# A change to a kernel

A Trainium2 kernel in raw Bass. Each change is traced through the code before it is run; then its result is given, and at the end why.

## The inputs

The reference program's inputs, by name, type and shape:

~~~text
x: float32 [2, 1024, 256]
ctx_768: float32 [2, 154, 192]
L0_attn_Wq: float32 [256, 256]
L0_attn_bq: float32 [256]
L0_attn_Wk: float32 [256, 256]
L0_attn_bk: float32 [256]
L0_attn_Wv: float32 [256, 256]
L0_attn_bv: float32 [256]
L0_attn_Wf: float32 [256, 256]
L0_attn_bf: float32 [256]
L0_xattn_Wq: float32 [256, 256]
L0_xattn_bq: float32 [256]
L0_xattn_Wk: float32 [192, 256]
L0_xattn_bk: float32 [256]
L0_xattn_Wv: float32 [192, 256]
L0_xattn_bv: float32 [256]
L0_xattn_Wo: float32 [256, 256]
L0_xattn_bo: float32 [256]
L0_ffn_router_w: float32 [256, 8]
L0_ffn_w1: float32 [8, 256, 704]
L0_ffn_v1: float32 [8, 256, 704]
L0_ffn_w2: float32 [8, 704, 256]
L0_ffn_bias: float32 [256]
L1_attn_W_qkv: float32 [256, 768]
L1_attn_b_qkv: float32 [768]
L1_attn_W_out: float32 [256, 256]
L1_attn_b_out: float32 [256]
L1_xattn_wq: float32 [256, 256]
L1_xattn_bq: float32 [256]
L1_xattn_wk: float32 [192, 256]
L1_xattn_bk: float32 [256]
L1_xattn_wv: float32 [192, 256]
L1_xattn_bv: float32 [256]
L1_xattn_wo: float32 [256, 256]
L1_xattn_bo: float32 [256]
L1_ffn_g1: float32 [256]
L1_ffn_Wq: float32 [256, 256]
L1_ffn_Wdkv: float32 [256, 128]
L1_ffn_Wuk: float32 [128, 256]
L1_ffn_Wuv: float32 [128, 256]
L1_ffn_Wo: float32 [256, 256]
L1_ffn_g2: float32 [256]
L1_ffn_gate_w: float32 [256, 8]
L1_ffn_w1: float32 [8, 256, 512]
L1_ffn_w2: float32 [8, 512, 256]
~~~

## The kernel

This version passes the check below. Parts that the changes do not touch are left out, as marked.

~~~python
from contextlib import ExitStack
import numpy as np
import concourse.bass as bass
from concourse import mybir
F32 = mybir.dt.float32
BF16 = mybir.dt.bfloat16
I32 = mybir.dt.int32
U32 = mybir.dt.uint32
ACT = mybir.ActivationFunctionType
ALU = mybir.AluOpType
AX = mybir.AxisListType
ds = bass.ds
# ... lines 13 to 34 left out
def wait(eng, sem, value, start=0):
# ... lines 36 to 41 left out
def attention_steps(mode, keys):
    steps = []
    for qh in range(2):
        blocks = range(-(-keys // P))
        if mode == "bwd":
            blocks = [b for b in reversed(blocks) if b >= 4 * qh]
        elif mode in ("fwd", "causal"):
# ... lines 49 to 59 left out
def path_lengths(tasks):
    users, kinds, tail = {key: [] for key in tasks}, {}, {}
    for key, (eng, us, lag, needs) in tasks.items():
        for x in needs:
            if x in tasks:
                users[x].append((key, tasks[x][2]))
        same = kinds.setdefault(key[0], [])
        if same:
            users[key[0], same[-1]].append((key, 0.0))
        same.append(key[1])
    def tail_of(key):
        if key not in tail:
            tail[key] = tasks[key][1] + max([lag + tail_of(x) for x, lag in users[key]], default=tasks[key][2])
        return tail[key]
    for key in tasks:
        tail_of(key)
    for key in (("ahead", 0), ("esplit", 0), ("eload", 0)):
        if key in tail:
            tail[key] += 1000.0
    return tail
def order_by(tasks, rank):
    kinds = {}
    for kind, n in tasks:
        kinds.setdefault(kind, []).append(n)
    needs = {key: [x for x in tasks[key][3] if x in tasks] for key in tasks}
    place, free, end, order = {kind: 0 for kind in kinds}, {}, {}, {}
    for _ in range(len(tasks)):
        ready = []
        for kind, numbers in kinds.items():
            if place[kind] < len(numbers):
                key = (kind, numbers[place[kind]])
                if all(x in end for x in needs[key]):
                    eng = tasks[key][0]
                    ready.append((max([free.get(eng, 0.0)] + [end[x] for x in needs[key]]), eng, key))
        first = min(ready)
        start, eng, key = max([x for x in ready if x[1] == first[1] and x[0] <= first[0] + 0.1],
                              key=lambda x: rank[x[2]])
        free[eng] = start + tasks[key][1]
        end[key] = free[eng] + tasks[key][2]
        order.setdefault(eng, []).append(key)
        place[key[0]] += 1
    return order, max([us for eng, us in free.items() if eng != "SP"] + [end.get(("eload", 0), 0.0) - 2.0])
def list_order(tasks):
# ... lines 103 to 106 left out
    for turn in range(150):
        shift = dict(zip(kinds, draw.uniform(-8.0, 8.0, len(kinds))))
        other = {key: (rank if turn % 2 else tail)[key] + shift[key[0]] + draw.uniform(-0.5, 0.5) for key in tasks}
# ... lines 110 to 113 left out
def best_plan(attention, turns, **ranges):
    draw = np.random.RandomState(1)
    best = None
    for turn in range(turns):
        attention.choice = {key: draw.uniform(lo, hi) if turn else first for key, (first, lo, hi) in ranges.items()}
        attention.shake = draw if turn % 2 else None
        attention.plan()
        if best is None or attention.est < best[0]:
# ... lines 122 to 144 left out
class SelfAttention:
    def __init__(self, name, modes, alibi, q_scr, k_scr, n_early=None):
# ... lines 147 to 170 left out
        self.moved_early = self.n_early == len(self.units[0])
# ... lines 172 to 188 left out
    def plan(self):
        score = [sum(0.03 + max(0.05, w / 2400) + (0.06 if diag is not None else 0) for _ in range(HG))
# ... lines 191 to 211 left out
        self.early = [("A", 0, n) for n in range(self.n_early)] + ([("MT", 0)] if self.moved_early else [])
# ... lines 213 to 216 left out
        n_mx, moved = self.n_early, int(self.moved_early)
# ... lines 218 to 312 left out
class CrossAttention:
    def __init__(self, name, clip, q_scr, n):
# ... lines 315 to 319 left out
        self.moved_early = True
# ... lines 321 to 327 left out
    def plan(self):
# ... lines 329 to 361 left out
        while n_st < nj * np_ or n_mx < 4 * nj or n_pv < 2 * nj or moves:
# ... lines 363 to 375 left out
            if n_pv < 2 * nj:
# ... lines 377 to 384 left out
                elif self.clip and waiting and not ready:
                    clip_until(exps[waiting[0]])
                    continue
# ... lines 388 to 441 left out
def build_decoder(nc, a, out):
    stack = ExitStack()
    with stack:
# ... lines 445 to 449 left out
        def sem(name):
            if name not in sems:
                sems[name] = stack.enter_context(nc.semaphore(name))
            return sems[name]
# ... lines 454 to 656 left out
        def token_stage(name, wn, source, norm, rms, outs, w, x_out=True, h_rows=None, final=False,
                        early_sp=None, following=None, between_sp=None, next_weights=True, layer=None):
            def t(n):
                return sem(f"tok_{n}")
            def out_sem(place):
                return sem(f"{name}_out{place}")
            wo = w.get("wo")
# ... lines 664 to 666 left out
            for both in ((0, 1), (2, 3)):
# ... lines 668 to 676 left out
                if following and both[0] == 0:
# ... lines 678 to 684 left out
            nqk = len(qk_no)
# ... lines 686 to 690 left out
            def make_plan():
                tasks = {}
                def task(eng, kind, n, us, lag, *needs):
                    tasks[kind, n] = (eng, us, lag, needs)
                normed = "norm" if rms is None else "rms"
                if layer is not None:
                    task("SP", "cload", 0, 5.0, 5.0, ("load", 5))
                for p in range(n_pairs if has_in else 0):
                    if source == "proj":
                        task("PE", "prj", p, 1.75, 0.2, ("add", p - 4))
                    else:
                        task("SP", "load", p, 1.0, 2.8 + 1.4 * p if p < 4 else 5.0, ("add", p - 4), ("sum", p - 4))
                    if final and p % 2:
                        task("ACT", "diag", p, 0.9, 0.15)
                        task("PE", "sum", p, 2.6, 0.2, ("diag", p), ("load", p))
                        task("DVE", "moments", p, 1.25, 0.15, ("sum", p))
                    else:
                        task("DVE", "add", p, 0.75 if source == "proj" else 1.9, 0.15, ("prj", p), ("load", p),
# ... lines 709 to 717 left out
                    if rms is not None:
# ... lines 719 to 729 left out
                    if final:
                        task("SP", "final", p, 0.5, 2.0, ("norm", p))
                for u, (kind, o, f, part, half) in enumerate(units):
# ... lines 733 to 735 left out
                    task("PE", "unit", u, {"klat": 0.9, "vlat": 0.9, "logits": 0.95}.get(kind, 1.75), 0.2, *needs)
# ... lines 737 to 739 left out
                    elif u in qk_no:
                        before = [v for v, n in qk_no.items() if n == qk_no[u] - NPLACE]
                        task("ACT", "first", u, 0.7, 0.15, ("unit", u), *[("store", v) for v in before])
                        task("DVE", "evict", u, 0.8, 0.15, ("first", u), *[("third", v) for v in before])
                        task("ACT", "second", u, 0.63, 0.15, ("evict", u))
                        task("POOL", "third", u, 1.17, 0.2, ("second", u))
                        task("SP", "store", u, 0.9, 3.0, ("third", u))
                    elif kind == "logits":
                        task("ACT", "flat", u, 0.65, 0.15, ("unit", u), ("turn", u - 2))
                        task("PE", "turn", u, 0.5, 0.2, ("flat", u))
                        task("DVE", "evict", u, 0.25, 0.15, ("turn", u))
                    else:
                        task("DVE", "evict", u, 0.8, 0.15, ("unit", u))
                if following:
                    crossed = following.keys < S
                    task("SP", "ahead", 0, 1.6 if crossed else 5.5, 3.5, *[("store", v) for v in needed[0]])
                    if crossed:
                        task("SP", "ahead2", 0, 1.6, 3.0, ("ahead", 0), *[("store", v) for v in needed[1]])
                    free = ("prj", n_pairs - 1), ("add", n_pairs - 1), *context_ends(layer)
                    task("POOL", "eclear", 0, 0.4, 0.2)
                    for n, (us, us_dve) in enumerate(following.early_costs()):
                        task("PE", "early", n, us, 0.2, ("ahead", 0), ("eclear", 0), ("etake", n - 2), *free)
                        task("DVE", "etake", n, us_dve, 0.15, ("early", n))
                    if following.moved_early:
# ... lines 764 to 770 stand in the diff
            def ring(p):
                return slice(2 * (p % 4), 2 * (p % 4) + 2)
            def on_pe(p):
                return final and p % 2 == 1
            def summed(eng, p):
                if final:
                    eng.wait_ge(t("prj_ps" if on_pe(p) else "r"), p // 2 + 1)
                else:
                    eng.wait_ge(t("r"), p + 1)
            def row_of(u):
                if on_pe(u // 2):
                    return bank[u // 4][:, (u % 2) * D:(u % 2) * D + D]
                return r_tok[:, u % TPB, :]
            def tiles(p):
                return slice(2 * p, 2 * p + 2)
            def h_row(u):
                return h_rows[:, u % h_rows.shape[1], :]
            def tr_row(u):
                return x_tok[:, u, :] if rms is None else h_row(u)
            def stored(n):
                return 32 * (n // NPLACE)
# ... lines 792 to 801 stand in the diff
                    sp.dma_start(rows.rearrange("(k r) t -> r k t", k=3),
                                 places[j * 64:j * 64 + 64, n % NPLACE, :, :]).then_inc(out_sem(n % NPLACE), 16)
            def load_rows(sp, p):
                if p >= 4:
                    summed(sp, p - 4)
                for k in range(2):
                    sp.dma_start(gathered[:, k, ring(p), :],
                                 y_rows[1 + k * T + 256 * p:1 + k * T + 256 * p + 256, :]
                                 .rearrange("(t p) d -> p t d", p=P)).then_inc(t(f"rows{p % 4}"), 16)
            def store_rows(act, p):
                rows = x_tok if rms is None else h_rows
                act.wait_ge(t("xs" if rms is None else "h"), 2 * p + 2)
                act.dma_start(x_rows[256 * p:256 * p + 256, :].rearrange("(t p) d -> p t d", p=P), rows[:, tiles(p), :])\
                    .then_inc(sem(f"{name}_rows_out"), 16)
            def store_out(sp, p):
                sp.wait_ge(t("xs"), 2 * p + 2)
                sp.dma_start(out[p // 4, p % 4 * 256:p % 4 * 256 + 256, :].rearrange("(t p) d -> p t d", p=P),
                             x_tok[:, tiles(p), :]).then_inc(t("out"), 16)
            def sp_prog(sp):
                if wn is not None and source == "proj" and next_weights:
                    load_weights(sp, wn + 1)
# ... lines 823 to 828 stand in the diff
                            load_weights(sp, wn + 1)
                    elif kind == "final":
                        store_out(sp, n)
                    elif kind == "store":
                        store_unit(sp, n)
                    elif kind == "ahead":
                        half_stored(sp, 0)
                        load_first(sp, following)
# ... lines 837 to 848 stand in the diff
                for u in needed[f]:
                    sp.wait_ge(out_sem(qk_no[u] % NPLACE), 32 * (qk_no[u] // NPLACE + 1))
            def all_stored(eng):
                for place in range(NPLACE if nqk else 0):
                    eng.wait_ge(out_sem(place), stored(nqk))
# ... lines 854 to 859 stand in the diff
                        between_sp(sp, p)
            def pool_third(pool, u):
                n = qk_no[u]
                s = n % NPLACE
                pool.wait_ge(t("second"), n + 1)
                nc.gpsimd.tensor_tensor(places[:, s, 2, :], rest[:, s, :], places[:, s, 1, :],
                                        ALU.subtract).then_inc(t("third"), 1)
            def pool_norm(pool, p):
                hold(pool, t("mv"), 2 * p + 2, t("held_pool"))
                nc.gpsimd.tensor_scalar(rstd[:, 0, ring(p)], mv[:, 0, ring(p), 1], 1e-5, None, ALU.add)\
                    .then_inc(t("pool_n"), 1)
                pool.wait_ge(t("pool_n"), 2 * p + 1)
                nc.gpsimd.tensor_tensor(rstd[:, 0, ring(p)], rstd[:, 0, ring(p)], halves[:, 0:2], ALU.pow)\
                    .then_inc(t("pool_n"), 1)
            def pool_rms(pool, p):
                sl, base = ring(p), 4 * p
                pool.wait_ge(t("mv2"), 2 * p + 2)
                nc.gpsimd.tensor_tensor(rstd[:, 1, sl], mv[:, 1, sl, 0], mv[:, 1, sl, 0], ALU.mult)\
                    .then_inc(t("pool_r"), 1)
                pool.wait_ge(t("pool_r"), base + 1)
                nc.gpsimd.tensor_tensor(rstd[:, 1, sl], rstd[:, 1, sl], mv[:, 1, sl, 1], ALU.add)\
                    .then_inc(t("pool_r"), 1)
# ... lines 882 to 891 left out
            def pool_prog(pool):
                for kind, n in plan.get("POOL", []):
                    if kind == "third":
# ... lines 895 to 907 left out
                    elif kind == "esplit":
                        following.maxima.pool_split(pool, 0)
                if any(kind == "more" for kind, n in plan.get("POOL", [])):
# ... lines 911 to 934 left out
            def act_first(act, u):
# ... lines 936 to 940 left out
                if kind == "qk" and o[2] is not None:
# ... lines 942 to 960 left out
            def act_prog(act):
                if source == "comb":
                    nc.scalar.activation(idle_col, eps_col[:, 0:1], ACT.Sqrt).then_inc(t("table"), 1)
                if wn is not None:
                    weights_ready(act, wn)
                for kind, n in plan.get("ACT", []):
                    if kind == "keep":
                        store_rows(act, n)
                    elif kind == "root":
                        act_root(act, n)
                    elif kind == "norm":
                        act_norm(act, n)
                    elif kind == "diag":
                        act_diag(act, n)
                    elif kind == "xts":
                        act_xts(act, n)
                    elif kind == "flat":
                        act_flat(act, n)
                    elif kind == "latent":
                        act_latent(act, n)
                    elif kind == "first":
                        act_first(act, n)
                    elif kind == "second":
                        act_second(act, n)
                    elif kind == "cfirst":
# ... lines 986 to 991 stand in the diff
            def pe_sum(pe, p):
                pe.wait_ge(t("diag"), p // 2 + 1)
                pe.wait_ge(t(f"rows{p % 4}"), 32 * (p // 4 + 1))
                for u in (2 * p, 2 * p + 1):
                    nc.tensor.matmul(row_of(u), ident, x_tok[:, u, :], start=True, stop=False)
                    for k in range(2):
                        last = nc.tensor.matmul(row_of(u), diag_of(u, k), gathered[:, k, u % TPB, :],
                                                start=False, stop=(k == 1))
                last.then_inc(t("prj_ps"), 1)
            def pe_prj(pe, p):
                wait(pe, t("r"), p - 3)
                for u in (2 * p, 2 * p + 1):
                    for c in range(DC):
                        last = nc.tensor.matmul(bank[p % 4][:, (u % 2) * D:(u % 2) * D + D], att_all[:, c, u * P:u * P + P],
                                                wo[:, c, :], start=(c == 0), stop=(c == DC - 1))
                last.then_inc(t("prj_ps"), 1)
            def pe_trx(pe, p):
                pe.wait_ge(t("xs" if rms is None else "h"), 2 * p + 2)
                wait(pe, t("xts"), p - 1)
                for u in (2 * p, 2 * p + 1):
                    for c in range(DC):
# ... lines 1013 to 1058 left out
            def banks_free(pe):
# ... lines 1060 to 1062 left out
                if layer is not None:
                    context.banks_free(pe, layer)
            def pe_prog(pe):
                if wn is not None:
                    weights_ready(pe, wn)
                for kind, n in plan.get("PE", []):
# ... lines 1069 to 1082 left out
                    elif kind == "early":
                        if n == 0:
                            banks_free(pe)
                        following.maxima.pe(pe, 0, n)
                    elif kind == "emove":
                        following.maxima.pe_move(pe, 0)
# ... lines 1089 to 1110 left out
            def dve_moments(dve, p, n, src, ready, value, done):
                if ready is None:
# ... lines 1113 to 1141 left out
            def dve_unit(dve, u):
# ... lines 1143 to 1148 left out
                elif kind in ("qk", "klat"):
# ... lines 1150 to 1153 left out
                    wait(dve, t("third"), n + 1 - NPLACE)
                    bias = o[2] if kind == "qk" else None
                    if bias is None:
# ... lines 1157 to 1181 left out
            def dve_prog(dve):
                if wn is not None:
                    weights_ready(dve, wn)
                for kind, n in plan.get("DVE", []):
# ... lines 1186 to 1190 left out
                    elif kind == "moments":
                        dve_moments(dve, n, 1, rows, t("r"), n + 1, "mv2")
                    elif kind == "shift":
                        dve_shift(dve, n)
                    elif kind == "norm":
                        dve_norm(dve, n)
                    elif kind == "again":
                        dve_moments(dve, n, 1, [x_tok[:, u, :] for u in (2 * n, 2 * n + 1)], t("xs"), 2 * n + 2, "mv2")
                    elif kind == "rms":
                        dve_rms(dve, n)
                    elif kind == "evict":
                        dve_unit(dve, n)
                    elif kind == "cclear":
                        context.dve_clear(dve, layer)
                    elif kind == "cbias":
                        context.dve_bias(dve, n)
                    elif kind == "crest":
                        context.dve_rest(dve, n)
                    elif kind == "cmove":
                        context.dve_values(dve, n)
                    elif kind == "etake":
# ... lines 1212 to 1219 stand in the diff
        def load_context_rows(sp):
            ct = ats.rearrange("p t d -> p (t d)")[:, 0:2 * NB * SC].rearrange("p (c t) -> p c t", c=2)
            for c, n in enumerate((P, CW - P)):
                sp.dma_start(ct[0:n, c, :], a["ctxT"][c * P:c * P + n, :]).then_inc(sem("ctx_in"), 16)
        def context_ends(layer):
            return () if layer is None else (("cmove", 4 * layer + 3), ("cbias", 2 * layer + 1))
        class ContextPart:
            def __init__(self, wn):
                self.wn = wn
                self.ct = ats.rearrange("p t d -> p (t d)")[:, 0:2 * NB * SC].rearrange("p (c t) -> p c t", c=2)
                self.vx = o_flat.rearrange("p (l g b n w) -> p l g b n w", l=2, g=4, b=NB, n=2)
                self.rows = (P, CW - P)
                self.n_tok = NB * SC
                self.kunits = [(l, f) for l in range(2) for f in range(2)]
                self.vunits = [(l, b, kb) for l in range(2) for b in range(NB) for kb in range(2)]
            def t(self, n):
                return sem(f"ctx_{n}")
            def tasks(self, task, layer):
                task("POOL", "czero", 0, 2.2, 0.2)
                task("DVE", "cclear", 0, 1.5, 0.15, ("czero", 0))
                for n in (2 * layer, 2 * layer + 1):
# ... lines 1241 to 1246 left out
                    task("SP", "cstore", n, 1.8, 3.0, ("cthird", n))
# ... lines 1248 to 1251 left out
            def load(self, sp, layer):
                load_context_rows(sp)
                if layer == 0:
                    load_weights(sp, self.wn)
                else:
                    for dst, src in ctx1_loads:
                        sp.dma_start(dst, src, allow_slow_non_contiguous=True).then_inc(sem(f"weights{self.wn}"), 16)
            def weights_there(self, eng, layer):
                eng.wait_ge(sem(f"weights{self.wn}"), 16 * (len(wdefs[self.wn]) + layer * len(ctx1_loads)))
            def store(self, sp, n):
                t, (l, f) = self.t, self.kunits[n]
                sp.wait_ge(t("third"), n + 1)
# ... lines 1264 to 1323 left out
            def pool_third(self, pool, n):
                t, s = self.t, n % 2
                pool.wait_ge(t("second"), n + 1)
                nc.gpsimd.tensor_tensor(parts[:, s, 2, 0:self.n_tok], u_f[:, s, 0:self.n_tok],
                                        parts[:, s, 1, 0:self.n_tok], ALU.subtract).then_inc(t("third"), 1)
# ... lines 1329 to 1337 left out
            def dve_bias(self, dve, n):
# ... lines 1339 to 1341 left out
                wait(dve, t("third"), n - 1)
# ... lines 1343 to 1390 left out
        class SelfMaxima:
            def __init__(self, at):
# ... lines 1393 to 1396 left out
                self.first_added = next((e[1:] for e in at.events if e[0] == "A" and at.adds(*e[1:])), None)
                assert not any(at.adds(0, n) for n in range(len(at.units[0])))
            def t(self, n):
                return sem(f"att_{n}")
            def region(self, turn):
                return psum[:, 1024 * (turn % 2):1024 * (turn % 2) + 1024]
            def load(self, sp, j):
                at, t = self.at, self.t
                g, qh = at.jobs[j]
                sp.wait_ge(t("m_parts"), j + 1)
                for n in range(3):
                    sp.dma_start(stk[g % 3][0][at.mrow + n:at.mrow + n + 1, qh, :, :]
                                 .rearrange("o h (b q) -> o (h b) q", q=P),
                                 m_parts2[j % 2][0:16, n, :]).then_inc(t(f"mld{j % 2}"), 16)
            def pe(self, pe, j, n):
# ... lines 1412 to 1423 left out
                dcol = {"fwd": width - P, "causal": width - P, "bwd": 0}.get(mode)
                pitch = {4: max(P, width if width in (P, 2 * P) else P), 2: 512, 1: 1024}[len(heads)]
                for n_h, h in enumerate(heads):
                    base = n_h * pitch
                    for lo in range(0, width, 512):
                        hi = min(width, lo + 512)
                        masked = on_pe and dcol is not None and lo <= dcol < hi
# ... lines 1431 to 1490 left out
        class CrossMaxima:
            def __init__(self, at):
                self.at = at
            def t(self, n):
                return sem(f"att_{n}")
            def region(self, turn):
                return psum[:, 1024 * (turn % 2):1024 * (turn % 2) + 1024]
            def load(self, sp, j):
                at, t = self.at, self.t
                g, qh = at.jobs[j]
                s, i = at.groups[g]
                sp.wait_ge(t("m_parts"), j + 1)
                for n in range(3):
                    sp.dma_start(q_all[s][STK + n:STK + n + 1, i, qh, :, :].rearrange("o h (b q) -> o (h b) q", q=P),
                                 m_parts2[j % 2][0:16, n, :]).then_inc(t(f"mld{j % 2}"), 16)
# ... lines 1506 to 1561 left out
            def t(self, n):
                return sem(f"att_{n}")
# ... lines 1564 to 1595 left out
        def self_attention_stage(at, bias=None, early_sp=None, extra_sp=None, rows_free=None):
            def t(n):
                return sem(f"att_{n}")
# ... lines 1599 to 1602 left out
            maxima = at.maxima
# ... lines 1604 to 1609 left out
            def sp_prog(sp):
# ... lines 1611 to 1613 left out
                if not at.moved_early:
                    maxima.load(sp, 0)
                for g in range(ng):
                    maxima.load(sp, 2 * g + 1)
# ... lines 1618 to 1623 left out
                    if g + 1 < ng:
                        maxima.load(sp, 2 * g + 2)
# ... lines 1626 to 1633 left out
            def widen_masks():
                wide_mask = maxima.wide_mask
# ... lines 1636 to 1638 left out
            def pool_prog(pool):
# ... lines 1640 to 1645 left out
                for e in at.events:
                    if e[0] == "MT":
                        j = e[1]
                        maxima.pool_split(pool, j)
# ... lines 1650 to 1659 left out
            def pe_scores(pe, k, n):
# ... lines 1661 to 1672 left out
                for n_h, h in enumerate(heads):
                    b = bank[st_bank[no % 3]]
                    at0 = n_h * width
                    last = nc.tensor.matmul(b[:, at0:at0 + width], kk[0:rows, h, kb * P:kb * P + P],
                                            q[0:rows, qh, h, c0:c1], start=True, stop=diag is None)
                    if diag is not None:
# ... lines 1679 to 1694 left out
            def pe_prog(pe):
                for e in at.events:
                    if e[0] == "A":
                        maxima.pe(pe, e[1], e[2])
# ... lines 1699 to 1702 left out
                    elif e[0] == "MT":
                        maxima.pe_move(pe, e[1])
            def act_prog(act):
                for k, (j, kb, c0, c1, diag, first, end) in enumerate(at.steps):
                    wait(act, t("pv"), k + 1 - at.ahead)
                    if k == 2:
                        at.places_free(act)
                    for n, heads in enumerate(at.spans[k]):
                        no = at.spans_before[k] + n
                        width = c1 - c0
                        act.wait_ge(t("st_ps"), no + 1)
                        nc.scalar.activation(
                            probs[k % at.ahead][:, heads[0]:heads[-1] + 1, c0:c1],
                            bank[st_bank[no % 3]][:, 0:len(heads) * width].rearrange("p (h q) -> p h q", q=width),
                            ACT.Exp, scale=QSCALE).then_inc(t("p"), 1)
            def dve_prog(dve):
                for e in at.events:
                    if e[0] == "A":
                        maxima.dve(dve, e[1], e[2])
                    elif e[0] == "MT":
                        maxima.dve_move(dve, e[1])
                    elif e[0] == "OC":
                        outputs.dve_take(dve, e[1])
# ... lines 1726 to 1732 stand in the diff
            main = [prob[:, 0], prob[:, 1], w2_high[:, 0:HG * 512].rearrange("p (h q) -> p h q", h=HG)]
            packed = [w2_high[:, HG * 512 + 512 * n:HG * 512 + 512 * n + 512] for n in range(3)]
            floors = [floor_t[:, n, :] for n in range(HG)] + [arena[:, floor_base + 512 * n:floor_base + 512 * n + 512]
                                                              for n in range(2)]
            nf = len(floors)
            st_bank, o_bank = (4, 5, 6), 7
            maxima = at.maxima
            ng, np_ = len(at.groups), len(at.parts)
            rows = STK
            outputs = Outputs(at, [2 * j + 2 for j in range(len(at.jobs))])
            def place(j, n):
                return main[j % 3][:, n, :] if n < HG else packed[j % 3]
            def sp_prog(sp):
                load_queries(sp, at, 2)
                load_queries(sp, at, 3)
                for g in range(ng):
                    maxima.load(sp, 2 * g + 1)
                    if g + 4 < ng:
                        load_queries(sp, at, g + 4)
                    if g + 1 < ng:
                        maxima.load(sp, 2 * g + 2)
            def pool_prog(pool):
# ... lines 1755 to 1757 left out
                for e in at.events:
                    if e[0] == "MT":
                        j = e[1]
                        maxima.pool_split(pool, j)
# ... lines 1762 to 1804 left out
            def pe_prog(pe):
                for e in at.events:
                    if e[0] == "A":
                        maxima.pe(pe, e[1], e[2])
# ... lines 1809 to 1812 left out
                    elif e[0] == "MT":
                        maxima.pe_move(pe, e[1])
# ... lines 1815 to 1827 left out
                    if j == 0 and tile == HG:
                        at.places_free(act)
                    nc.scalar.activation(place(j, tile), src, ACT.Exp, scale=QSCALE).then_inc(t("p"), 1)
            def act_prog(act):
                for e in at.events:
                    if e[0] == "ST":
                        act_exp(act, e[1], e[2])
            def dve_clip(dve, j, n):
                dve.wait_ge(t("p"), at.part(j, "S", n) + 1)
                nc.vector.scalar_tensor_tensor(out=place(j, n), in0=place(j, n), scalar=1.0,
                                               in1=floors[(j * at.tiles + n) % nf], op0=ALU.min, op1=ALU.max)\
                    .then_inc(t("clip"), 1)
            def dve_prog(dve):
                for e in at.events:
                    if e[0] == "A":
                        maxima.dve(dve, e[1], e[2])
                    elif e[0] == "MT":
                        maxima.dve_move(dve, e[1])
                    elif e[0] == "CL":
                        dve_clip(dve, e[1], e[2])
                    elif e[0] == "OC":
                        outputs.dve_take(dve, e[1])
# ... lines 1850 to 1856 stand in the diff
                return sem(f"route_{n}")
            def tile_of(n, k=NX):
                return scratch[:, n * NT * NX:n * NT * NX + NT * k].rearrange("p (t e) -> p t e", t=NT)
            lg, tmp, oh1, lg2, oh2, ex, pos = (tile_of(n) for n in range(7))
            sums = scratch[:, 8 * 128:8 * 128 + NX]
            earlier, before_it = (scratch[:, 17 * 128 + n * 64:17 * 128 + n * 64 + 64]
                                  .rearrange("p (e f) -> p e f", e=NX) for n in range(2))
            small = scratch[:, 10 * 128:11 * 128]
            m1, m2, mr, e2, den, s1 = (small[:, n * NT:n * NT + NT] for n in range(6))
            few = scratch[:, 11 * 128:11 * 128 + 64]
            tiles_f, tiles_i, start, base = (few[:, n * 8:n * 8 + 8] for n in (0, 1, 2, 3))
            oh_both = scratch[:, 2 * 128:6 * 128].rearrange("p (k n) -> p k n", k=2)[:, :, 0:NT * NX]\
                .rearrange("p k (t e) -> p k t e", t=NT)
            tiles_i = tiles_i.bitcast(I32)
            ohb = scratch[:, 12 * 128:12 * 128 + 64].bitcast(BF16)
            cmp = scratch[:, 13 * 128:13 * 128 + NTILE * (NX - 1)].rearrange("p (n e) -> p n e", n=NTILE)
            te_f = scratch[:, 16 * 128:16 * 128 + NTILE]
            at = [exp_base]
            def buf(n):
                at[0] += n
                assert at[0] <= route_base - 4 * 64
                return arena[:, at[0] - n:at[0]]
# ... lines 1879 to 1893 left out
            def dve_prog(dve):
# ... lines 1895 to 1900 left out
                for src, m, oh in ((lg, m1, oh1), (lg2, m2, oh2)):
# ... lines 1902 to 1906 left out
                    if oh is oh1:
# ... lines 1908 to 1961 left out
            def pe_prog(pe):
# ... lines 1963 to 1978 left out
            def act_prog(act):
# ... lines 1980 to 1982 left out
                act.wait_ge(t("counts"), 5)
                act.wait_ge(t("cells"), 2)
                nc.scalar.activation(signed[:, :, 0, :], at_tile, ACT.Copy, scale=lane_f).then_inc(t("signed"), 1)
            def pool_prog(pool):
                nc.gpsimd.memset(earlier, 1.0).then_inc(t("iota"), 1)
                nc.gpsimd.iota(count_i, pattern=[[1, P]], base=0, channel_multiplier=0)
                nc.gpsimd.iota(kt_i, pattern=[[1, 2 * NT]], base=0, channel_multiplier=0)
                nc.gpsimd.iota(spare_i, pattern=[[P, NTILE]], base=1 + 2 * T, channel_multiplier=1)
                nc.gpsimd.iota(lane_i, pattern=[[1, 1]], base=1, channel_multiplier=1).then_inc(t("iota"), 1)
                pool.wait_ge(t("iota"), 2)
                nc.gpsimd.affine_select(out=earlier, in_=earlier, compare_op=ALU.is_gt, fill=0.0,
                                        base=0, pattern=[[1, NX], [-1, NX]], channel_multiplier=0)\
                    .then_inc(t("counts"), 1)
                nc.gpsimd.tensor_copy(count_b, count_i).then_inc(t("counts"), 1)
                nc.gpsimd.tensor_copy(kt_f, kt_i).then_inc(t("counts"), 1)
                nc.gpsimd.tensor_copy(spare, spare_i).then_inc(t("counts"), 1)
                nc.gpsimd.tensor_copy(lane_f, lane_i).then_inc(t("counts"), 1)
                if blank is not None:
                    pool.wait_ge(t("counts"), 5)
                    nc.gpsimd.memset(blank, 0.0).then_inc(sem("blank_rows"), 1)
                pool.wait_ge(sem(f"{before}_rows_out"), 16 * NT // 2)
# ... lines 2004 to 2010 stand in the diff
        def fetch_rows(name, n):
            nc.gpsimd.indirect_dma_start(
                out=fetched[:, n % 2, :], out_offset=None, in_=x_rows,
                in_offset=bass.IndirectOffsetOnAxis(ap=row_ids[:, 0, n:n + 1].bitcast(U32), axis=0))\
                .then_inc(sem(f"{name}_in{n % 2}"), 16)
        def expert_stage(name, gated, F, wu, w2, weights_wait, bias=None, extra_sp=None):
            def t(n):
                return sem(f"experts_{n}")
            nf = (F + P - 1) // P
            fw = [min(P, F - n * P) for n in range(nf)]
            whole, few = F // P * P, F % P
            up = 2 if gated else 1
            assert not few or gated and 2 * few == P
            n_chunks = up * F // P
            at = [exp_base]
            def buf(n):
                at[0] += n
                return arena[:, at[0] - n:at[0]]
            xin = buf(2 * D).rearrange("p (s d) -> p s d", s=2)
            xT = buf(2 * D).rearrange("p (s c q) -> p s c q", s=2, c=DC)
            yo = buf(2 * D).rearrange("p (s d) -> p s d", s=2)
# ... lines 2032 to 2048 left out
            def pool_prog(pool):
# ... lines 2050 to 2105 left out
            def pe_prog(pe):
# ... lines 2107 to 2146 left out
            def act_prog(act):
# ... lines 2148 to 2173 left out
                    cols = slice(0, nf * P) if w == 0 else slice(nf * P, n_chunks * P)
                    wait(dve, t("up"), (n - 1) * up + w + 1)
                    nc.vector.tensor_copy(own[:, :, cols], wu[:, ds(e, 1), :, cols].rearrange("p o c f -> p (o c) f"))                        .then_inc(t(f"own{w}"), 1)
            def dve_tile(dve, n, s, more=True):
                if more:
                    copy_own(dve, n + 1)
                if not gated:
                    return
                dve.wait_ge(t("g"), n + 1)
                last = nc.vector.tensor_tensor(hT[:, s, 0:whole], hT[:, s, 0:whole],
                                               region(s)[:, nf * P:nf * P + whole], ALU.mult)
                if few:
                    last = nc.vector.tensor_tensor(hT[0:few, s, whole:whole + P], hT[0:few, s, whole:whole + P],
                                                   region(s)[0:few, whole:whole + P], ALU.mult)
                last.then_inc(t("h"), 1)
            def dve_prog(dve):
                weights_wait(dve)
                copy_own(dve, 0)
                dve_tile(dve, 0, 0)
                with dve.Fori(0, (NTILE - 3) // 2) as i:
                    dve_tile(dve, 2 * i + 1, 1)
                    dve_tile(dve, 2 * i + 2, 0)
# ... lines 2196 to 2202 stand in the diff
        v = weights(("mat", g("L0_attn_Wq")), ("mat", g("L0_attn_Wk")), ("mat", g("L0_attn_Wv")),
                    ("row", g("L0_attn_bv")), ("col", g("L0_attn_bq")), ("col", g("L0_attn_bk")))
        W["t0"] = dict(zip(("wq", "wk", "wv", "bv", "bq", "bk"), v))
        v = weights(("mat", g("L0_xattn_Wk")), ("mat", g("L0_xattn_Wv")), ("row", g("L0_xattn_bv")),
                    ("col", g("L0_xattn_bk")))
        w_ctx = [dict(zip(("wk", "wv", "bv", "bk"), v))]
        ctx1_loads = []
        w_ctx.append({"bv": late[:, 4 * D:5 * D], "bk": late[:, 5 * D:5 * D + DC]})
        for n, key in enumerate(("wk", "wv")):
            w_ctx[1][key] = late[:, 2 * n * D:2 * n * D + 2 * D].rearrange("p (c d) -> p c d", c=2)
            for c, k in enumerate((P, CW - P)):
                ctx1_loads.append((w_ctx[1][key][0:k, c, :], g(f"L1_xattn_{key}")[c * P:c * P + k, :]))
        ctx1_loads.append((w_ctx[1]["bv"], g("L1_xattn_bv").partition_broadcast(P)))
        ctx1_loads.append((w_ctx[1]["bk"], g("L1_xattn_bk").rearrange("(c p) -> p c", p=P)))
        v = weights(("mat", g("L0_attn_Wf")), ("row", g("L0_attn_bf")), ("mat", g("L0_xattn_Wq")), ("col", g("L0_xattn_bq")))
        W["t1"] = dict(zip(("wo", "brow", "wq", "bq"), v))
        v = weights(("mat", g("L0_xattn_Wo")), ("row", g("L0_xattn_bo")), ("mat", g("L0_ffn_router_w")))
        W["t2"] = dict(zip(("wo", "brow", "router"), v))
        qkv = g("L1_attn_W_qkv")
        bqkv = g("L1_attn_b_qkv")
        v = weights(("mat", qkv[:, 0:D]), ("mat", qkv[:, D:2 * D]), ("mat", qkv[:, 2 * D:3 * D]),
                    ("row", bqkv[2 * D:3 * D]), ("col", bqkv[0:D]), ("col", bqkv[D:2 * D]), ("row", g("L0_ffn_bias")))
# ... lines 2225 to 2268 left out
        for at in (at0, at1, mla):
            at.maxima = SelfMaxima(at)
        for at in (xa0, xa1):
            at.maxima = CrossMaxima(at)
        w = W["t0"]
        context = ContextPart(1)
        token_stage("t0", 0, "x", False, None,
                    [("qk", w["wq"], w["bq"], q_halves), ("qk", w["wk"], w["bk"], k_scr),
                     ("v", w["wv"], w["bv"])], w, following=at0, layer=0)
# ... lines 2278 to 2286 left out
        token_stage("t1", 2, "proj", True, None, [("qk", w["wq"], w["bq"], q_halves)], w,
                    early_sp=first_context, following=xa0)
# ... lines 2289 to 2297 left out
        token_stage("t3", 4, "comb", True, None,
                    [("qk", w["wq"], w["bq"], q_halves), ("qk", w["wk"], w["bk"], k_scr),
                     ("v", w["wv"], w["bv"])], w, following=at1, layer=1)
# ... lines 2301 to 2306 left out
        token_stage("t4", 5, "proj", True, None, [("qk", w["wq"], w["bq"], q_halves)], w,
                    early_sp=second_context, following=xa1)
        cross_attention_stage(xa1, (6, W["t5"]["brow"]))
        w = W["t5"]
        token_stage("t5", 6, "proj", True, w["g1"],
                    [("latent", w["wdkv"]), ("qk", w["wq"], None, q_halves), ("klat", w["wuk"], k_scr),
                     ("vlat", w["wuv"])], w, h_rows=h_few, following=mla)
# ... lines 2314 to 2317 left out
        routing_stage("rt1", False, "t6", "ex1")
        expert_stage("ex1", False, F1, wu1, w2_1, weights1_wait)
        token_stage("t7", None, "comb", True, None, [], {}, x_out=False, final=True)
        family = {"t": "tok_", "c": "ctx_", "a": "att_", "x": "att_", "m": "att_", "r": "route_", "e": "experts_"}
        idle_bank = {"t0": 2, "at0": 4, "t1": 2, "xa0": 4, "rt0": 7, "ex0": 6, "t3": 2, "at1": 4, "t4": 2, "xa1": 4,
                     "t5": 0, "mla": 4, "rt1": 7, "ex1": 6}
        idle_turns = {"t0": 20, "at0": 11, "t1": 27, "xa0": 11, "rt0": 26, "ex0": 55, "t3": 15, "at1": 11, "t4": 12, "xa1": 11,
                      "t5": 9, "mla": 11, "rt1": 22, "ex1": 38}
        def keep_running(pe, name):
            if name == "t5":
                pe.wait_ge(sem("att_taken"), len(mla.early) - 1)
            for _ in range(idle_turns[name]):
                nc.tensor.matmul(bank[idle_bank[name]][:, 0:P], ident, ident, start=True, stop=True)
        def run(eng, key):
            for n, (name, progs) in enumerate(stages):
                if n:
                    eng.wait_ge(stage_done, 5 * n)
                    if key == "pool":
                        kind = family.get(stages[n - 1][0][0])
                        for other, handle in sems.items():
                            if kind and other.startswith(kind):
                                eng.sem_clear(handle)
# ... lines 2340 to 2346 stand in the diff
                if f"{key}_behind" in progs:
                    progs[f"{key}_behind"](eng)
                if key == "pe" and name in idle_turns:
                    keep_running(eng, name)
        block = stack.enter_context(nc.Block())
        @block.sync
        def _(sp):
            run(sp, "sp")
        @block.tensor
        def _(pe):
            run(pe, "pe")
        @block.scalar
        def _(act):
            run(act, "act")
        @block.vector
        def _(dve):
            run(dve, "dve")
        @block.gpsimd
        def _(pool):
            run(pool, "pool")
NAMES = ['L0_attn_Wq', 'L0_attn_bq', 'L0_attn_Wk', 'L0_attn_bk', 'L0_attn_Wv', 'L0_attn_bv', 'L0_attn_Wf', 'L0_attn_bf',
         'L0_xattn_Wq', 'L0_xattn_bq', 'L0_xattn_Wk', 'L0_xattn_bk', 'L0_xattn_Wv', 'L0_xattn_bv', 'L0_xattn_Wo',
# ... lines 2369 to 2411 left out
        elif name in OUT_NAMES:
            arrays[name] = slots_inside(arrays[name])
        elif name in ("L1_attn_W_qkv", "L1_attn_b_qkv"):
# ... lines 2415 to 2431 left out
~~~

## The check

Each version is built for the chip and then run in the instruction-level simulator with its race detector on. The run must end, and the outputs must be finite and agree with the reference within bounds. A version can fail by a data race, a semaphore race, a deadlock, NaN or inf, wrong values, a read of memory that it has not written, or a refusal by the build. The simulator fills memory that was never written with NaN and refuses most reads of bytes that still belong to an earlier tile.

## Change 1, to the kernel above

~~~diff
--- before.py
+++ after.py
@@ -764,7 +764,7 @@
                         task("PE", "emove", 0, 0.3, 0.2, ("etake", n))
                         task("DVE", "eneg", 0, 0.3, 0.15, ("emove", 0))
                         task("POOL", "esplit", 0, 2.6 if crossed and following.clip else 2.0, 0.2, ("eneg", 0))
-                        task("SP", "eload", 0, 1.6, 2.0, ("esplit", 0))
+                        task("SP", "eload", 0, 0.0, 3.8, ("esplit", 0))
                 if layer is not None:
                     context.tasks(task, layer)
                 return list_order(tasks)
@@ -792,10 +792,12 @@
             def half_end(half):
                 return half_ends[half] if half >= 0 else 0
             plan, plan_us = make_plan()
+            last_store = next((n for kind, n in reversed(plan.get("SP", [])) if kind == "store"), None)
             def store_unit(sp, u):
                 kind, o, f, half, _ = units[u]
                 n = qk_no[u]
-                sp.wait_ge(t("third"), n + 1)
+                if u != last_store:
+                    sp.wait_ge(t("third"), n + 1)
                 for j in range(2):
                     dst = o[-1][f, j, half // 2]
                     rows = dst[half % 2] if len(dst.shape) == 3 else dst[:, half % 2 * 512:half % 2 * 512 + 512]
@@ -823,6 +825,8 @@
                 if early_sp:
                     early_sp(sp)
                 for kind, n in plan.get("SP", []):
+                    if (kind, n) == ("store", last_store):
+                        continue
                     if kind == "load":
                         load_rows(sp, n)
                         if n == 3 and wn is not None and next_weights:
@@ -837,12 +841,12 @@
                     elif kind == "ahead2":
                         half_stored(sp, 1)
                         load_queries(sp, following, 1)
-                    elif kind == "eload":
-                        following.maxima.load(sp, 0)
                     elif kind == "cload":
                         context.load(sp, layer)
                     elif kind == "cstore":
                         context.store(sp, n)
+                if last_store is not None:
+                    sp.wait_ge(t("third"), nqk)
                 if final:
                     sp.wait_ge(t("out"), 16 * n_pairs)
             def half_stored(sp, f):
@@ -854,6 +858,8 @@
             if following:
                 following.places_free = all_stored
             def sp_stored(sp):
+                if last_store is not None:
+                    store_unit(sp, last_store)
                 all_stored(sp)
                 if between_sp:
                     for p in range(n_pairs):
@@ -986,6 +992,8 @@
                         context.act_first(act, n)
                     elif kind == "csecond":
                         context.act_second(act, n)
+                if following and following.moved_early:
+                    act.wait_ge(sem("att_m_parts"), 1)
             def diag_of(u, k):
                 at0 = rest_base + 128 * (4 * (u // 4) + 2 * (u % 2) + k)
                 return arena[:, at0:at0 + P]
@@ -1212,8 +1220,12 @@
                         following.maxima.dve(dve, 0, n)
                     elif kind == "eneg":
                         following.maxima.dve_move(dve, 0)
+            def act_maxima(act):
+                following.maxima.load(act, 0)
             progs = {"sp": sp_prog, "dve": dve_prog, "pool": pool_prog, "act": act_prog, "sp_behind": sp_stored}
-            progs["undrained"] = "pool"
+            if following and following.moved_early:
+                progs["act_behind"] = act_maxima
+            progs["undrained"] = ("pool", "sp", "act") if following and following.moved_early else ("pool", "sp")
             if units or source == "proj" or final:
                 progs["pe"] = pe_prog
             stages.append((name, progs))
@@ -1726,7 +1738,7 @@
                     elif e[0] == "OT":
                         outputs.dve_turn(dve, e[1])
             stages.append((at.name, {"sp": sp_prog, "pool": pool_prog, "pe": pe_prog, "act": act_prog, "dve": dve_prog,
-                                     "undrained": "pool"}))
+                                     "undrained": ("pool",)}))
         def cross_attention_stage(at, bias=None):
             def t(n):
                 return sem(f"att_{n}")
@@ -1850,7 +1862,7 @@
                     elif e[0] == "OT":
                         outputs.dve_turn(dve, e[1])
             stages.append((at.name, {"sp": sp_prog, "pool": pool_prog, "pe": pe_prog, "act": act_prog, "dve": dve_prog,
-                                     "undrained": "pool"}))
+                                     "undrained": ("pool",)}))
         scratch = arena[:, route_base:route_base + 20 * NT * NX]
         def routing_stage(name, soft_all, before, experts, extra_sp=None, blank=None):
             def t(n):
@@ -2004,7 +2016,7 @@
                 pool.wait_ge(t("x_id"), 1)
                 fetch_rows(experts, 0)
                 fetch_rows(experts, 1)
-            progs = {"dve": dve_prog, "pe": pe_prog, "act": act_prog, "pool": pool_prog, "undrained": "pool"}
+            progs = {"dve": dve_prog, "pe": pe_prog, "act": act_prog, "pool": pool_prog, "undrained": ("pool",)}
             if extra_sp:
                 progs["sp"] = extra_sp
             stages.append((name, progs))
@@ -2196,7 +2208,7 @@
                 dve_tile(dve, NTILE - 2, 1)
                 dve_tile(dve, NTILE - 1, 0, False)
             progs = {"sp": sp_prog, "pool": pool_prog, "pe": pe_prog, "act": act_prog, "dve": dve_prog,
-                     "undrained": "pool"}
+                     "undrained": ("pool",)}
             stages.append((name, progs))
         g = a.get
         W = {}
@@ -2340,7 +2352,7 @@
                 if key in progs:
                     progs[key](eng)
                 if n + 1 < len(stages):
-                    if key == progs.get("undrained"):
+                    if key in progs.get("undrained", ()):
                         eng.sem_inc(stage_done, 1)
                     else:
                         eng.drain().then_inc(stage_done, 1)
~~~

### Trace

1. Hunks in order.
- Task costs: `eload` becomes 0.0 us with lag 3.8; it touches the SP plan only.
- `last_store` is the last `store` in the SP plan, and `store_unit` skips its `third` wait for that unit.
- `sp_prog` skips that store, drops the `eload` branch and adds `sp.wait_ge(t("third"), nqk)`.
- `sp_stored` issues that store behind the stage; it touches `places`, the q/k scratch and `{name}_out*`.
- `act_prog` ends with a wait on `att_m_parts` >= 1.
- `act_maxima` issues `load(act, 0)`, touching `m_parts2[0]`, `stk` or `q_all`, and `att_mld0`.
- `undrained` becomes a tuple, adding `sp` and, with a moved early tile, `act`.
- Five other stage tables use `("pool",)`, and `run` tests `in`.

2. Types of `undrained`. Can a string remain? With `key in progs.get("undrained", ())`, a string would match substrings. All six printed assignments are tuples: token, two attention, routing, expert, plus the token stage's two-branch choice. Each stage still gives five increments of `stage_done`, one per engine, and each engine waits 5n before adding its next one. The count holds.

3. The skipped store. `order_by` takes each kind in task order, so the last `store` is the qk unit with the highest u, numbered n = nqk-1. Hand run with nqk = 8: stores 0 to 6 wait for `third` 1 to 7 and go out in `sp_prog`; unit 7 is passed over; then SP waits for `third` >= 8. That is the value unit 7's own wait would have had. `pool_third` increments on completion of the subtract that writes `places[:, s, 2, :]`, so the data is there. Parts 0 and 1 of `places` were made before it on the same chain (`first`, `evict`, `second`), and `third` reads part 1.

4. Does `store_unit` in `sp_stored` meet a cleared semaphore? Pool clears `tok_*` after `stage_done` reaches 5n, and SP may still be in its behind part. The last unit skips `t("third")`, and `all_stored` waits on `out_sem`, named `t0_out0` and so on. Those names do not start with `tok_`. The remaining `tok_third` wait stands before SP's increment. The clear is ordered after it.

5. Can SP wait for a store it has not yet issued? `half_stored(sp, f)` waits on `out_sem(qk_no[u] % NPLACE)` for the units in `needed[f]`, inside `sp_prog`. If the last unit were in `needed`, SP would block for ever. The loop is `for both in ((0, 1), (2, 3))`, and the filling likely takes only the first pair of parts; the list's body is left out. In `store_out`, `out[p // 4, ...]` shows 4 pairs of 256 tokens to a batch, so parts 0 and 1 are batch 0. The last qk unit comes from the later pair on this reading. The plan also places `ahead` after the stores of `needed[0]`, which are early units. Nothing printed puts the last unit there.

6. Other waits on the last store's `out_sem`. The `first` task needs `("store", v)` only for v numbered NPLACE lower, so no unit waits on the last. `places_free` is awaited by ACT in the following attention at `k == 2`, or in the cross stage at `tile == HG`. SP issues the store before it waits for the next stage, so the store depends on nothing from that stage. No cycle arises. Reuse of the `places` bytes is still gated by the same full counts, and SP itself passes `all_stored` before any later query load.

7. The stages without qk units (logits, and t7 with no units) have no `store` in the plan, so `next(..., None)` gives None. The skip test compares `("store", None)` with nothing that occurs, and both new branches are off.

8. The moved load. `eload` entries still come through the SP loop, match no branch and do nothing. `load(act, 0)` waits `att_m_parts` >= 1, then issues three DMAs, raising `att_mld0` by 48. A DMA from ACT is legal: it is a plain SBUF copy, and the Trainium skill lists ACT as an HWDGE issuer. In `sp_prog` of self attention `if not at.moved_early` guards its load 0, and the opposite condition guards `act_behind`; exactly one issuer remains. The cross stage has `moved_early = True` and starts at load 1.

9. Sharing `mld0` between two queues: load 2 by SP also raises it. Could load 2's counts stand in for load 0's? Load 2 waits for `m_parts` >= 3, after the split that rewrites `m_parts2[0]`; the split's waits are left out. Two DMAs on SP's queue were not ordered in completion either, so the guard must already be a wait on counts, and moving the issuer does not alter it.

10. A stale `att_m_parts`: at t1, Pool clears `att_*` left by at0 while ACT may already run t1. Could ACT's new wait pass on the old count? It is the last act of `act_prog`. Before it, ACT's `second` follows DVE `evict`, which waits `wait(dve, t("third"), n + 1 - NPLACE)`, a Pool increment made after the clear; the normalising work in t1 also goes through `pool_n`. In t0 no attention came before, and t3 follows an expert stage. With more units than places, ACT is behind the clear.

11. Deadlock of the new ACT wait: `esplit` needs `eneg`, `emove`, the `etake`s, the `early` matmuls and `ahead`. ACT has issued all its planned work by then, and SP reaches `ahead` without ACT's end. It ends.

12. ACT without a drain. The Trainium skill says a sequencer increment can fire with engine work still in flight. Which ACT result has no consumer? `second` is awaited by `pool_third`, and SP waits for all `nqk` of those before its increment. `csecond` feeds `cthird`, which `context.store` awaits on SP. `xts`, latent and norm results feed PE, which drains. Activations therefore have finished through other engines' increments. `keep` is a DMA, which a drain of ACT would not await; its semaphore is `{name}_rows_out`.

13. One residue: in t3, a `comb` stage with `following`, the Sqrt on `idle_col` raises `t("table")`, and no printed line waits on it. Pool later clears `tok_table`. Is the increment ordered before the clear? It is the first ACT instruction; the skill calls ScalarE's queue strict FIFO, and dozens of later activations whose increments are awaited follow it. On that order the increment precedes the clear, though no direct wait states it.

14. SP without a drain: SP computes nothing, and its DMAs were never covered by a drain, only by their semaphores. `context.store` and `load_first` keep theirs.

15. Weighing: no certain fault appears. Open risks are the `tok_table` clear in t3 (C) and an unseen `needed` holding the last unit (D). The riskiest new access is the last store's read of `places` after the stage's increment; `sp.wait_ge(t("third"), nqk)` closes its input, and `all_stored` its end. The forecast is a pass.

Verdict before the run: it passes the check (chance of passing: 73 in 100).

### Result

The version passed the check.

## Why change 1 passed

A near version failed with a semaphore race:

~~~text
SemaphoreRace: Pool (I-20855) clears semaphore 108:tok_third from 16 to 0 and is not ordered after SP (I-146)'s wait for it >= 16, which this update can make false again: on hardware the wait may pass before that, after it, or never.
~~~

From that version to this one:

~~~diff
--- before.py
+++ after.py
@@ -797,5 +797,6 @@
                 kind, o, f, half, _ = units[u]
                 n = qk_no[u]
-                sp.wait_ge(t("third"), n + 1)
+                if u != last_store:
+                    sp.wait_ge(t("third"), n + 1)
                 for j in range(2):
                     dst = o[-1][f, j, half // 2]
~~~

The most fragile edit moves the last store into `sp_stored`, which runs as `sp_behind`, after SP has given its `stage_done` increment. Pool waits `eng.wait_ge(stage_done, 5 * n)` and then clears every semaphore whose name starts with `tok_`. A `tok_third` wait in the behind part would have nothing ordering it before that clear.

Two lines keep it right. `if u != last_store:` drops the wait from the moved store, and `sp.wait_ge(t("third"), nqk)` performs it in `sp_prog`, before the increment. In the behind part the moved store then waits on nothing, and `all_stored` waits only on `{name}_out…` semaphores, which the `tok_` clear does not touch. What `between_sp` waits on there is not printed, and the change leaves that call as it was.

The near version differs only in lacking the `if`. Its message names that pair: Pool clears `tok_third` from 16 to 0, unordered after SP's wait for it >= 16. The earlier wait in `sp_prog` was still there, so the data was ready; the repeated wait itself was the fault. In the kernel before the change the wait stood in `sp_prog`, ahead of SP's drain and increment.

The deciding rule, that a clear must be ordered after each wait it can make false, comes from the message. The order of wait, increment and clear comes from the code.

The trace in hindsight. Step 4 decided it: "The remaining `tok_third` wait stands before SP's increment."

Two counts are false. Step 1, "Five other stage tables use `("pool",)`": four do, self attention, cross attention, routing and expert. Step 2, "All six printed assignments": there are five, since the token stage's choice is the token assignment itself.

Step 1's "it touches the SP plan only" is false too: `path_lengths` carries the `eload` cost into the ranks of the tasks it depends on, on other engines as well, and `order_by` counts its end in the estimate.

Step 3's nqk = 8 was assumed; the message shows a stage with 16.

Step 5 rests on the left-out filling of `needed`, and step 9 on the split's unseen waits. Step 10 assumes more units than places, and NPLACE is not printed. Step 12's remark on a drain and a DMA has no printed support.

The pass settles the `tok_table` and `needed` doubts for the simulator; a chip was not run.

To carry over. When work moves behind an engine's stage-done increment, check every semaphore it still waits on against the clears that the increment releases, and make any such wait before the increment.
